# A change to a kernel

A Trainium2 kernel in raw Bass. Each change is traced through the code before it is run; then its result is given, and at the end why.

## The inputs

The reference program's inputs, by name, type and shape:

~~~text
L0_attn_hidden_states: float32 [1, 2048, 128]
L0_attn_Wi: float32 [128, 128]
L0_attn_Wg: float32 [128, 128]
L0_attn_Wo: float32 [128, 128]
L0_attn_A_diag: float32 [128]
L0_attn_B_param: float32 [128, 128, 2]
L0_attn_C_param: float32 [128, 128, 2]
L0_attn_D: float32 [128]
L0_attn_dt: float32 [128]
L0_attn_norm_weight: float32 [128]
L0_ffn_Wg: float32 [128, 128]
L0_ffn_bg: float32 [128]
L0_ffn_We: float32 [8, 128, 128]
L0_ffn_be: float32 [8, 128]
L1_attn_W_qkv: float32 [128, 384]
L1_attn_b_qkv: float32 [384]
L1_attn_W_o: float32 [128, 128]
L1_attn_b_o: float32 [128]
L1_ffn_Wqkv: float32 [6, 128, 3072]
L1_ffn_q_scale: float32 [6, 64]
L1_ffn_k_scale: float32 [6, 64]
L1_ffn_Wo: float32 [6, 1024, 128]
L1_ffn_ln_g: float32 [6, 128]
L1_ffn_ln_b: float32 [6, 128]
L1_ffn_W1: float32 [6, 128, 682]
L1_ffn_b1: float32 [6, 682]
L1_ffn_W2: float32 [6, 341, 128]
L1_ffn_b2: float32 [6, 128]
~~~

## The kernel

This version passes the check below. Parts that the changes do not touch are left out, as marked.

~~~python
import concourse.bass as bass
import concourse.mybir as mybir
from contextlib import ExitStack
from types import SimpleNamespace
fp32, bf16, u32 = mybir.dt.float32, mybir.dt.bfloat16, mybir.dt.uint32
ACT = mybir.ActivationFunctionType
ALU = mybir.AluOpType
AX = mybir.AxisListType
P = 128
T = 2048
TILES = T // P
BT = 512
BLOCKS = T // BT
DEPTH = 6
HEADS, DH = 16, 64
INNER = HEADS * DH
GROUPS = 4
GW = 4 * DH
WINDOW = 32
PREV = WINDOW
QC = 64
KC = QC + PREV
QK_SCALE = 8.0
INNER2 = int(P * 4 * 2 / 3)
EPS = 1e-5
PRODUCTS = ((0, 0), (0, 1), (1, 0), (0, 2), (2, 0), (1, 1))
KPROD = 8 * len(PRODUCTS)
CONSTS = (("ident", P), ("ones32", P), ("ones_mean", P), ("mask", 2 * 4 * KC), ("causal", 2 * P), ("iota8", 8),
          ("base_tab", 4 * (BT + PREV)))
INPUTS = ('L0_attn_hidden_states', 'L0_attn_Wi', 'L0_attn_Wg', 'L0_attn_Wo', 'L0_attn_A_diag', 'L0_attn_B_param',
# ... lines 31 to 38 stand in the diff
        def _(dve):
            for t in range(TILES):
                dve.bn_stats(r.stats[:, t, :], r.x[:, t, :]).then_inc(sem.stats, 1)
            dve.wait_ge(sem.stats, (k + 1) * TILES)
            for t in range(TILES):
                dve.bn_aggr(r.moments[:, t, :], r.stats[:, t, :]).then_inc(sem.aggregated, 1)
            dve.wait_ge(sem.std_ready, k + 1)
            dve.reciprocal(r.rstd[:, :], r.std[:, :]).then_inc(sem.rstd_ready, 1)
            dve.wait_ge(sem.rstd_ready, k + 1)
            for t in range(TILES):
                dve.tensor_scalar(r.x_norm[:, t, :], r.x[:, t, :], r.moments[:, t, 0:1], r.rstd[:, t:t + 1],
                                  ALU.subtract, ALU.mult).then_inc(sem.x_normed, 1)
        @block.scalar
        def _(act):
            act.wait_ge(sem.aggregated, (k + 1) * TILES)
            act.activation(r.std[:, :], r.moments[:, :, 1], ACT.Sqrt, bias=r.eps[:, 0:1]).then_inc(sem.std_ready, 1)
            for q in range(TILES // 4):
                act.wait_ge(sem.x_transposed, k * 4 + q + 1)
                act.copy(to[:, to_first + q * BT:to_first + (q + 1) * BT], r.banks[q][:, :]).then_inc(sem.x_copied, 1)
        @block.tensor
        def _(pe):
            for t in range(TILES):
                pe.wait_ge(sem.x_normed, k * TILES + t + 1)
                mm = pe.transpose(r.banks[t // 4][:, (t % 4) * P:(t % 4 + 1) * P], r.x_norm[:, t, :], r.ident[:, :])
                if t % 4 == 3:
                    mm.then_inc(sem.x_transposed, 1)
def oscillators(nc, r, sem):
    CH, ST = r.CH, r.ST
    hT, xiT, bu, ys2 = r.hT, r.xiT, r.bu, r.y_osc
    banks = r.banks
    with nc.Block() as block:
        @block.sync
        def _(sp):
            for i, (dst, src) in enumerate(((r.wA[:, 0, :], r.d['L0_attn_Wi']), (r.wA[:, 1, :], r.d['L0_attn_Wg']),
                                            (r.wA[:, 2, :], r.d['L0_attn_Wo']),
                                            (r.bc_raw[:, 0, :], r.d['L0_attn_B_param'].rearrange("p h c -> p (h c)")),
                                            (r.bc_raw[:, 1, :], r.d['L0_attn_C_param'].rearrange("p h c -> p (h c)")))):
                sp.dma_start(dst, src).then_inc(sem.wA_loaded, 16)
            for i, name in enumerate(('L0_attn_A_diag', 'L0_attn_dt', 'L0_attn_D', 'L0_attn_norm_weight')):
                sp.dma_start(r.colsA[:, i:i + 1], r.d[name].rearrange("(p o) -> p o", o=1)).then_inc(sem.colsA_loaded, 16)
        @block.gpsimd
        def _(pool):
            pool.wait_ge(sem.coefs_ready, 6)
            k = 0
            for s in range(r.N_POW - 1):
# ... lines 84 to 86 left out
                pool.tensor_tensor(r.pw_tmp[:, 1:2], m[:, 0:1], m[:, 1:2], ALU.add).then_inc(sem.powered, 1)
# ... lines 88 to 90 left out
                pool.tensor_scalar(nxt[:, 0:2], r.pw_tmp[:, 2:4], r.pw_tmp[:, 0:1], None, ALU.add).then_inc(sem.powered, 1)
# ... lines 92 to 95 left out
        def _(pe):
# ... lines 97 to 118 left out
            for t in range(TILES + 2):
# ... lines 120 to 130 left out
                if 1 <= t <= TILES:
# ... lines 132 to 135 left out
                    pe.transpose(banks[4 + u % 2][:, 0:P], r.gated[:, u % 2, :], r.ident[:, :]).then_inc(sem.o_turned, 1)
# ... lines 137 to 144 left out
        def _(act):
# ... lines 146 to 148 left out
            act.copy(r.wAT[:, 0:2, :].rearrange("p a n -> p (a n)"), banks[4][:, 0:2 * P]).then_inc(sem.wA_ready, 1)
            act.mul(r.wAT[:, 2, :], banks[4][:, 2 * P:3 * P], r.colsA[:, 3:4]).then_inc(sem.wA_ready, 1)
            act.wait_ge(sem.wA_turned, 2)
            act.copy(r.bcT[:, 0:3, :].rearrange("p a n -> p (a n)"), banks[5][:, 0:3 * P]).then_inc(sem.wA_ready, 1)
            act.mul(r.bcT[:, 3, :], banks[5][:, 3 * P:4 * P], -1.0).then_inc(sem.wA_ready, 1)
            for b in range(BLOCKS):
                act.wait_ge(sem.xi_made, b + 1)
                act.copy(xiT[:, b * BT:(b + 1) * BT], banks[b][:, :]).then_inc(sem.xi_copied, 1)
# ... lines 157 to 161 left out
            for t in range(TILES):
# ... lines 163 to 170 left out
                act.copy(r.gatedT[:, t % 2, :], banks[4 + t % 2][:, 0:P]).then_inc(sem.oT_copied, 1)
        @block.vector
        def _(dve):
# ... lines 174 to 181 left out
            link(dve.tensor_scalar(ct[:, 1:2], ct[:, 0:1], 1.0, None, ALU.add))
            link(dve.reciprocal(co[:, 2:3], ct[:, 1:2]))
            link(dve.tensor_scalar(ct[:, 2:3], ca[:, 0:1], 0.0, co[:, 2:3], ALU.max, ALU.mult))
            link(dve.tensor_scalar(ct[:, 3:4], ct[:, 2:3], co[:, 2:3], 1.0, ALU.mult, ALU.add))
# ... lines 186 to 202 left out
            def run(z, y, counter, keep):
                with dve.Fori(0, ST // 4) as j4:
                    for i in range(4):
# ... lines 206 to 209 left out
                        dve.scalar_tensor_tensor(r.drive[:, :, :], y_old, co[:, 1:2], now, ALU.mult, ALU.add).then_inc(counter, 1)
                        dve.wait_ge(counter, done + 1)
                        dve.scalar_tensor_tensor(z, z, co[:, 0:1], r.drive[:, :, :], ALU.mult, ALU.add).then_inc(counter, 1)
                        dve.wait_ge(counter, done + 2)
                        dve.scalar_tensor_tensor(y, z, co[:, 2:3], y_old, ALU.mult, ALU.add).then_inc(counter, 1)
# ... lines 215 to 223 left out
            for s in range(r.LOG_CH):
# ... lines 225 to 229 left out
                dve.scalar_tensor_tensor(dst[:, 0, :, d:CH], zs, g[:, 0:1], src[:, 0, :, d:CH], ALU.mult, ALU.add).then_inc(sem.doubled, 1)
                dve.scalar_tensor_tensor(dst[:, 1, :, d:CH], zs, g[:, 3:4], src[:, 1, :, d:CH], ALU.mult, ALU.add).then_inc(sem.doubled, 1)
                k2 += 3
                dve.wait_ge(sem.doubled, k2)
                dve.scalar_tensor_tensor(dst[:, 0, :, d:CH], ysrc, g[:, 2:3], dst[:, 0, :, d:CH], ALU.mult, ALU.add).then_inc(sem.doubled, 1)
                dve.scalar_tensor_tensor(dst[:, 1, :, d:CH], ysrc, g[:, 1:2], dst[:, 1, :, d:CH], ALU.mult, ALU.add).then_inc(sem.doubled, 1)
# ... lines 236 to 244 left out
            for t in range(TILES + 2):
                if t < TILES:
# ... lines 247 to 251 left out
                    dve.tensor_tensor(r.gated[:, t % 2, :], banks[t % 4][:, 0:P], r.silu[:, :], ALU.mult).then_inc(sem.o_gated, 1)
# ... lines 253 to 256 left out
    with nc.Block() as block:
        @block.scalar
        def _(act):
            act.activation(r.std[:, :], r.o_ss[:, :], ACT.Sqrt, bias=r.eps[:, 0:1], scale=1.0 / P).then_inc(sem.o_std, 1)
        @block.vector
        def _(dve):
# ... lines 263 to 265 left out
            for t in range(TILES):
                dve.scalar_tensor_tensor(r.x[:, t, :], r.a_out[:, t, :], r.rstd[:, t:t + 1], r.x[:, t, :], ALU.mult, ALU.add)
def experts(nc, r, sem):
    hT, banks = r.hT, r.banks
    with nc.Block() as block:
# ... lines 271 to 294 left out
        def _(dve):
            for t in range(TILES + 1):
# ... lines 297 to 317 left out
                if t >= 1:
                    u = t - 1
                    dve.wait_ge(sem.experts_scaled, u + 1)
                    dve.tensor_reduce(r.moe[:, u % 2, :], r.scaled_exp[:, u % 2, :, :].rearrange("p e f -> p f e"), AX.X, ALU.add
                                      ).then_inc(sem.experts_summed, 1)
                    dve.wait_ge(sem.experts_summed, u + 1)
                    dve.tensor_tensor(r.x[:, u, :], r.x[:, u, :], r.moe[:, u % 2, :], ALU.add).then_inc(sem.moe_added, 1)
        @block.scalar
        def _(act):
            for t in range(TILES):
# ... lines 328 to 332 left out
                act.activation(r.junk[:, :], banks[p][:, 0:P], ACT.Exp, bias=r.top_neg[:, p, :], accum_out=r.router_sum[:, p, :]
# ... lines 334 to 342 left out
def causal_projections(nc, r, sem):
    hT, banks = r.hT, r.banks
    with nc.Block() as block:
# ... lines 346 to 375 left out
        def _(dve):
            dve.wait_ge(sem.wC_loaded, 96)
            for s in range(2):
                for b in range(BLOCKS):
                    dve.wait_ge(sem.qkC_made, s * BLOCKS + b + 1)
                    dve.tensor_scalar(r.qkf[:, s, b * BT:(b + 1) * BT], banks[4 * s + b][:, :], r.cols_bqk[:, s:s + 1],
                                      8 ** -0.5 if s == 0 else 1.0, ALU.add, ALU.mult).then_inc(sem.qkC_read, 1)
# ... lines 383 to 395 left out
        def _(act):
            act.wait_ge(sem.v_cleared, 2)
            for q in range(4):
                act.wait_ge(sem.vC_made, q + 1)
                for j in range(4):
                    act.copy(r.v_aug[:, 4 * q + j, :, 0:8], banks[q][:, j * P:(j + 1) * P].rearrange("p (h d) -> p h d", d=8)
# ... lines 402 to 413 left out
    banks = r.banks
# ... lines 415 to 607 left out
def causal_output(nc, r, sem):
    banks = r.banks
    with nc.Block() as block:
# ... lines 611 to 625 left out
        def _(act):
            for t in range(TILES):
# ... lines 628 to 630 left out
                act.copy(r.aC_T[:, t % 2, :], banks[t % 2][:, 0:P]).then_inc(sem.aC_copied, 1)
        @block.vector
        def _(dve):
            for t in range(TILES):
                dve.wait_ge(sem.c_out, t + 1)
                dve.tensor_tensor(r.x[:, t, :], r.x[:, t, :], banks[2 + t % 2][:, 0:P], ALU.add).then_inc(sem.c_added, 1)
def windowed_attention(nc, L, r, sem):
    ys, raw_q, raw_k, squares = r.ys, r.raw_q, r.raw_k, r.squares
# ... lines 639 to 641 left out
    with nc.Block() as block:
        @block.sync
        def _(sp):
            lay = bass.ds(L, 1)
            sp.dma_start(r.wo[:, :, :], r.d_wo[lay].rearrange("l (c p) n -> p (l c) n", p=P)).then_inc(sem.ffn_loaded, 16)
            sp.dma_start(r.w1[:, :], r.d_w1[lay].rearrange("l p n -> p (l n)")).then_inc(sem.ffn_loaded, 16)
            sp.dma_start(r.w2[:, 0:2, :], r.d_w2[lay, 0:2 * P].rearrange("l (c p) n -> p (l c) n", p=P)).then_inc(sem.ffn_loaded, 16)
            sp.dma_start(r.w2[0:INNER2 - 2 * P, 2, :], r.d_w2[lay, 2 * P:INNER2].rearrange("l p n -> p (l n)")).then_inc(sem.ffn_loaded, 16)
            with sp.Fori(0, GROUPS) as g:
                n = L * GROUPS + g
                sp.wait_ge(sem.weights_copied, n * 3)
                for s in range(3):
                    sp.dma_start(r.w_stage[:, s, :],
                                 r.d_wqkv[lay, :, bass.ds(g * GW + s * INNER, GW)].rearrange("l p n -> p (l n)")
                                 ).then_inc(sem.weights_loaded, 16)
        @block.tensor
        def _(pe):
            with pe.Fori(0, GROUPS) as g:
                n = L * GROUPS + g
# ... lines 661 to 666 left out
                def project(b):
                    tokens = slice(PREV + b * BT, PREV + (b + 1) * BT)
# ... lines 669 to 728 left out
                    turn(b, 0)
                    for a in range(1, 4):
                        turn(b, a)
                        attend(b, a - 1)
                    attend(b, 3)
        @block.scalar
        def _(act):
            with act.Fori(0, GROUPS) as g:
                n = L * GROUPS + g
                def copy_raw(b, u):
                    if u == 0:
                        act.wait_ge(sem.multiplied, at(n, 8, b, 0))
                        act.wait_ge(sem.tail_copied, at(n, 2, b, 0))
                    act.wait_ge(sem.work_written, at(n, 10, b, u + 1))
                    to = raw_q[:, u, :] if u < 2 else raw_k[:, u - 2, PREV:]
                    act.copy(to, work[u % 2][:, :]).then_inc(sem.work_read, 1)
                def square(b, u):
                    act.wait_ge(sem.work_read, at(n, 10, b, u + 1))
                    src = raw_q[:, u, :] if u < 2 else raw_k[:, u - 2, PREV:]
                    act.activation(squares[:, u, :], src, ACT.Square).then_inc(sem.squared, 1)
                def copy_v(b, v):
                    act.wait_ge(sem.work_written, at(n, 10, b, 5 + v))
                    act.copy(r.v_win[0:KC, b % 2, 2 * v:2 * v + 2, :].rearrange("p c n -> p (c n)"),
                             work[v % 2][0:KC, :]).then_inc(sem.work_read, 1)
                def inverse_norms(b):
                    act.wait_ge(sem.rotated, at(n, 4, b, 0))
                    act.wait_ge(sem.tail_copied, at(n, 2, b, 0))
                    to = (r.inv_q[:, :], r.inv_k[:, PREV:])
                    for s in range(2):
                        act.wait_ge(sem.work_written, at(n, 10, b, 9 + s))
                        act.activation(to[s], work[s][:, :], ACT.Ln, bias=r.tiny[:, 0:1],
                                       scale=float(2 ** 20)).then_inc(sem.work_read, 1)
                    for s in range(2):
                        act.wait_ge(sem.work_read, at(n, 10, b, 9 + s))
                        act.activation(to[s], to[s], ACT.Exp, bias=r.half_shift[:, 0:1], scale=-0.5
                                       ).then_inc(sem.inverted_norms, 1)
                def exponentials(b, a):
                    act.wait_ge(sem.neg_max_ready, at(n, 4, b, a + 1))
                    for j in range(4):
                        e = act.activation(r.probs[:, a, j * KC:(j + 1) * KC], scores[a][:, j * KC:(j + 1) * KC], ACT.Exp,
                                           bias=r.neg_max[:, a, j:j + 1], scale=QK_SCALE,
                                           accum_out=r.sums[:, a, j:j + 1])
# ... lines 771 to 777 stand in the diff
                    copy_raw(0, u)
                for u in range(4):
                    square(0, u)
                for v in range(4):
                    copy_v(0, v)
                inverse_norms(0)
                for b in range(BLOCKS):
                    more = b + 1 < BLOCKS
                    exponentials(b, 0)
                    exponentials(b, 1)
                    if more:
                        copy_raw(b + 1, 0)
                        copy_raw(b + 1, 1)
                    exponentials(b, 2)
                    if more:
                        copy_raw(b + 1, 2)
                        copy_raw(b + 1, 3)
                    exponentials(b, 3)
                    if more:
                        for u in range(4):
                            square(b + 1, u)
                        for v in range(4):
                            copy_v(b + 1, v)
                        inverse_norms(b + 1)
                    copy_out(b, 0)
                    copy_out(b, 1)
        @block.vector
        def _(dve):
            dve.memset(raw_k[:, :, 0:PREV], 0.0).then_inc(sem.tables_ready, 1)
            dve.memset(r.inv_k[:, 0:PREV], 0.0).then_inc(sem.tables_ready, 1)
            lay = bass.ds(L, 1)
            for s, (tab, col) in enumerate(((0, 0), (1, 1), (0, 1), (1, 0))):
                dve.tensor_scalar(r.tab_q[:, s, :], r.base_tab[:, tab, PREV:], r.qk_scale[:, lay, col], None, ALU.mult
# ... lines 811 to 820 stand in the diff
                    for s in range(2):
                        dve.tensor_copy(r.w_qk[:, 2 * s:2 * s + 2, :].rearrange("p h (a d) -> p h a d", a=4),
                                        r.w_stage[:, s, :].rearrange("p (a h d) -> p h a d", a=4, h=2)
                                        ).then_inc(sem.weights_copied, 1)
                    dve.tensor_copy(r.w_v[:, :], r.w_stage[:, 2, :]).then_inc(sem.weights_copied, 1)
                def multiply(b):
                    dve.wait_ge(sem.summed, at(n, 4, b, 0))
                    for s, plane in enumerate((0, 1, 1, 0)):
                        dve.wait_ge(sem.work_read, at(n, 10, b, plane + 1))
                        dve.tensor_tensor(r.prod_q[:, s, :], raw_q[:, plane, :], r.tab_q[:, s, :], ALU.mult
                                          ).then_inc(sem.multiplied, 1)
                    dve.wait_ge(sem.tail_copied, at(n, 2, b, 0))
                    for s, plane in enumerate((0, 1, 1, 0)):
                        dve.wait_ge(sem.work_read, at(n, 10, b, plane + 3))
                        dve.tensor_tensor(r.prod_k[:, s, :], raw_k[:, plane, :], r.tab_k[:, s, :], ALU.mult
                                          ).then_inc(sem.multiplied, 1)
                def finish_rotation(b):
                    dve.wait_ge(sem.inverted_norms, at(n, 2, b, 2))
                    dve.wait_ge(sem.tail_copied, at(n, 2, b, 0))
                    for half in range(2):
                        dve.wait_ge(sem.summed, at(n, 4, b, half + 1))
                        dve.scalar_tensor_tensor(r.rot_q[:, half, :], r.inv_q[:, :], 1e12,
                                                 r.prod_q[:, 2 * half, :], ALU.min, ALU.mult).then_inc(sem.rotated, 1)
                    for half in range(2):
                        dve.wait_ge(sem.summed, at(n, 4, b, half + 3))
                        dve.scalar_tensor_tensor(r.rot_k[:, half, :], r.inv_k[:, :], 1e12,
                                                 r.prod_k[:, 2 * half, :], ALU.min, ALU.mult).then_inc(sem.rotated, 1)
                def maximum(b, a):
                    dve.wait_ge(sem.scored, at(n, 4, b, a + 1))
                    dve.tensor_reduce(r.row_max[:, a, :], scores[a][:, 0:4 * KC].rearrange("p (j k) -> p j k", j=4),
                                      AX.X, ALU.max).then_inc(sem.max_ready, 1)
                    dve.wait_ge(sem.max_ready, at(n, 4, b, a + 1))
                    dve.tensor_scalar(r.neg_max[:, a, :], r.row_max[:, a, :], -QK_SCALE, None, ALU.mult
                                      ).then_inc(sem.neg_max_ready, 1)
                def invert_sums(b, a):
                    dve.wait_ge(sem.exponentiated, at(n, 4, b, a + 1))
                    dve.reciprocal(r.inv_sums[:, a, :], r.sums[:, a, :]).then_inc(sem.sums_inverted, 1)
                def copy_turned(b, a):
                    dve.wait_ge(sem.turned, at(n, 4, b, a + 1))
                    if a >= 2:
                        dve.wait_ge(sem.attended, at(n, 4, b, a - 1))
                    else:
                        dve.wait_ge(sem.attended, at(n, 4, b, 0))
                    dve.tensor_copy(r.turned_sb[0:KC, a % 2, :], pt_ps[0:KC, :]).then_inc(sem.turned_copied, 1)
                take_weights()
                multiply(0)
                finish_rotation(0)
                for b in range(BLOCKS):
                    for a in range(4):
                        maximum(b, a)
                    invert_sums(b, 0)
                    invert_sums(b, 1)
                    if b + 1 < BLOCKS:
                        multiply(b + 1)
                    invert_sums(b, 2)
                    invert_sums(b, 3)
                    for a in range(4):
                        copy_turned(b, a)
                    if b + 1 < BLOCKS:
                        finish_rotation(b + 1)
        @block.gpsimd
        def _(pool):
            with pool.Fori(0, GROUPS) as g:
                n = L * GROUPS + g
                def sum_products(b):
                    for x, prod in enumerate((r.prod_q, r.prod_k)):
                        for half, op in ((0, ALU.subtract), (1, ALU.add)):
                            pool.wait_ge(sem.multiplied, at(n, 8, b, 4 * x + 2 * half + 2))
                            pool.tensor_tensor(prod[:, 2 * half, :], prod[:, 2 * half, :], prod[:, 2 * half + 1, :], op
                                               ).then_inc(sem.summed, 1)
# ... lines 891 to 904 stand in the diff
                    pool.tensor_tensor(probs, probs, r.inv_sums[:, a, :].unsqueeze(2).to_broadcast([P, 4, KC]), ALU.mult
                                       ).then_inc(sem.normalised, 1)
                sum_products(0)
                copy_tails(0)
                for b in range(BLOCKS):
                    for a in range(4):
                        normalise(b, a)
                    if b + 1 < BLOCKS:
                        sum_products(b + 1)
                        copy_tails(b + 1)
def output_and_ffn(nc, L, r, sem):
    banks = r.banks
    y = r.y
    lay = bass.ds(L, 1)
    MID = ((0, P), (P, P), (2 * P, INNER2 - 2 * P))
    def at(per_block, b, k):
        return L * (BLOCKS * per_block) + (b * per_block + k)
    with nc.Block() as block:
        def moments(pe, b):
            pe.wait_ge(sem.ffn_shifted, at(2, b, 2))
            pe.matmul(banks[2 + b % 2][:, :], r.ones_mean[:, :], r.shifted[:, b % 2, :], start=True, stop=True
                      ).then_inc(sem.mean_made, 1)
            pe.wait_ge(sem.centred_squared, at(1, b, 1))
            if b >= 2:
                pe.wait_ge(sem.logged, at(1, b, -1))
            pe.matmul(banks[4 + b % 2][:, :], r.ones_mean[:, :], r.centred_sq[:, b % 2, :], start=True, stop=True
                      ).then_inc(sem.variance_made, 1)
        def down(pe, b):
            pe.wait_ge(sem.gate_applied, at(3, b, 3))
            if b >= 1:
                pe.wait_ge(sem.ffn_added, at(1, b, 0))
            for m, (first, size) in enumerate(MID):
                mm = pe.matmul(banks[6][:, :], r.w2[0:size, m, :], r.inner[0:size, b % 2, m, :], start=m == 0, stop=m == 2)
            mm.then_inc(sem.ffn_made, 1)
        @block.tensor
        def _(pe):
            pe.wait_ge(sem.ffn_loaded, L * 64 + 64)
            for b in range(BLOCKS):
                cols = slice(b * BT, (b + 1) * BT)
                if b >= 2:
                    pe.wait_ge(sem.residual_added, at(1, b, -1))
                for c in range(8):
# ... lines 947 to 951 left out
            for b in range(BLOCKS):
# ... lines 953 to 957 left out
                for m, (first, size) in enumerate(MID):
                    for gate in (1, 0):
                        u = 6 * b + 2 * m + (1 - gate)
                        if b >= 1 and gate:
                            pe.wait_ge(sem.gated, at(3, b, m - 2))
                        elif b >= 1:
                            pe.wait_ge(sem.gate_applied, at(3, b, m - 2))
                        bank = banks[2 * m + gate]
                        pe.matmul(bank[0:size, :], r.w1[:, gate * INNER2 + first:gate * INNER2 + first + size],
                                  r.normed[:, b, :], start=True, stop=True).then_inc(sem.gate_made if gate else sem.value_made, 1)
                if b >= 1:
                    down(pe, b - 1)
            down(pe, BLOCKS - 1)
        def add_ffn(dve, b):
            cols = slice(1 + b * BT, 1 + (b + 1) * BT)
            dve.wait_ge(sem.ffn_made, at(1, b, 1))
            dve.scalar_tensor_tensor(y[:, cols], banks[6][:, :], r.b2[:, lay], y[:, cols], ALU.add, ALU.add
                                     ).then_inc(sem.ffn_added, 1)
        @block.vector
        def _(dve):
            for b in range(BLOCKS + 1):
                if b < BLOCKS:
                    cols = slice(1 + b * BT, 1 + (b + 1) * BT)
                    dve.wait_ge(sem.projected_out, at(1, b, 1))
                    dve.tensor_tensor(y[:, cols], banks[b % 2][:, :], y[:, cols], ALU.add).then_inc(sem.residual_added, 1)
                    dve.wait_ge(sem.residual_added, at(1, b, 1))
                    if b >= 2:
                        dve.wait_ge(sem.mean_made, at(1, b, -1))
                    dve.tensor_copy(r.shifted[0:64, b % 2, :], y[0:64, cols]).then_inc(sem.ffn_shifted, 1)
                    dve.tensor_copy(r.shifted[64:128, b % 2, :], y[64:128, b * BT:(b + 1) * BT]).then_inc(sem.ffn_shifted, 1)
                    dve.wait_ge(sem.ffn_shifted, at(2, b, 2))
                    dve.wait_ge(sem.mean_made, at(1, b, 1))
                    dve.tensor_tensor(r.centred[:, b % 2, :], r.shifted[:, b % 2, :], banks[2 + b % 2][:, :], ALU.subtract
                                      ).then_inc(sem.centred, 1)
                if b >= 1:
                    c = b - 1
                    dve.wait_ge(sem.inverse_std, at(1, c, 1))
                    dve.tensor_tensor(r.scaled[:, c % 2, :], r.centred[:, c % 2, :], r.inv_std[:, :], ALU.mult).then_inc(sem.scaled, 1)
                    dve.wait_ge(sem.scaled, at(1, c, 1))
                    dve.tensor_scalar(r.normed[:, c, :], r.scaled[:, c % 2, :], r.ln_gb[:, lay, 0], r.ln_gb[:, lay, 1],
                                      ALU.mult, ALU.add).then_inc(sem.ffn_normed, 1)
            for b in range(BLOCKS):
                for m, (first, size) in enumerate(MID):
                    dve.wait_ge(sem.gated, at(3, b, m + 1))
# ... lines 1002 to 1008 stand in the diff
            add_ffn(dve, BLOCKS - 1)
            dve.wait_ge(sem.ffn_added, at(1, 3, 1))
            dve.tensor_copy(r.ys[0:64, PREV:], y[0:64, 1:]).then_inc(sem.attn_shifted, 1)
# ... lines 1012 to 1017 stand in the diff
                    act.wait_ge(sem.variance_made, at(1, b, -1))
                act.activation(r.centred_sq[:, b % 2, :], r.centred[:, b % 2, :], ACT.Square).then_inc(sem.centred_squared, 1)
                act.wait_ge(sem.variance_made, at(1, b, 1))
                act.activation(r.log_var[:, :], banks[4 + b % 2][:, :], ACT.Ln, bias=r.eps[:, 0:1]).then_inc(sem.logged, 1)
                act.wait_ge(sem.logged, at(1, b, 1))
                if b >= 1:
                    act.wait_ge(sem.scaled, at(1, b, 0))
# ... lines 1025 to 1036 stand in the diff
o_gated oT_copied aT_added o_turned aout_made dt_exp sig_ready colchain coefs_ready state_zeroed osc1 osc2 osc_kept
doubled silu_ready o_std o_rstd
wB_loaded router_exp routed experts_scaled experts_made top_found top_neg index_found expert_found expert_cast
prob_ready selected experts_summed moe_added
wC_loaded parts_ready stacked qkC_made qkC_read vC_made v_cleared vC_copied ones3_set ones_placed
stack_loaded max_split max_placed taken v_taken part_max_done max_scored max_ready_c outputs_taken max_turned
exp_done weights_scored acc_copied valued outputs_turned max_reduced max_cut den_inverted
aC_copied aC_turned c_added c_out
ffn_loaded weights_copied weights_loaded work_read work_written squared rotated scored normalised turned_copied
turned out_copied attended multiplied tail_copied inverted_norms neg_max_ready max_ready exponentiated tables_ready
# ... lines 1047 to 1053 stand in the diff
        r = SimpleNamespace()
        sem = SimpleNamespace(**{name: ctx.enter_context(nc.semaphore(name)) for name in SEMAPHORES})
        def sb(name, shape, dt=fp32, within=None):
            return (within or ctx).enter_context(nc.sbuf_tensor(name, shape, dt))
        psum = ctx.enter_context(nc.psum_tensor("psum", [P, 8, BT], fp32))
        r.banks = [psum[:, i, :] for i in range(8)]
        r.pairs = [psum[:, 0:2, :], psum[:, 2:4, :]]
        r.d = ins
        r.x = sb("x", [P, TILES, P])
        r.ident = sb("ident", [P, P])
        r.ones32 = sb("ones32", [P, P])
        r.ones_mean = sb("ones_mean", [P, P])
        r.iota8 = sb("iota8", [P, 8])
        r.ident_bf = sb("ident_bf", [P, P], bf16)
        r.mask_bf = sb("mask_bf", [P, 2, 4 * KC], bf16)
        r.causal_bf = sb("causal_bf", [P, 2, P], bf16)
        r.ones_row = sb("ones_row", [1, P])
        r.eps = sb("eps", [P, 1])
        r.tiny = sb("tiny", [P, 1])
        r.half_shift = sb("half_shift", [P, 1])
        r.stats = sb("stats", [P, TILES, 6])
        r.moments = sb("moments", [P, TILES, 2])
        r.std = sb("std", [P, TILES])
        r.rstd = sb("rstd", [P, TILES])
        r.base_tab = sb("base_tab", [P, 4, BT + PREV])
        first = {}
        k = 0
        for name, cols in CONSTS:
            first[name] = k
            k += cols
        with ExitStack() as own:
            mask_f = sb("mask_f", [P, 2, 4 * KC], within=own)
            causal_f = sb("causal_f", [P, 2, P], within=own)
            with nc.Block() as block:
                @block.sync
                def _(sp):
                    sp.dma_start(r.x[:, :, :], ins['L0_attn_hidden_states'].rearrange("o (t p) c -> p (o t) c", p=P)).then_inc(sem.x_loaded, 16)
                    for name, to in (("ident", r.ident[:, :]), ("ones32", r.ones32[:, :]), ("ones_mean", r.ones_mean[:, :]),
                                     ("mask", mask_f[:, :, :].rearrange("p a n -> p (a n)")),
                                     ("causal", causal_f[:, :, :].rearrange("p a n -> p (a n)")), ("iota8", r.iota8[:, :]),
                                     ("base_tab", r.base_tab[:, :, :].rearrange("p a n -> p (a n)"))):
                        n = dict(CONSTS)[name]
                        sp.dma_start(to, const[:, first[name]:first[name] + n]).then_inc(sem.consts_loaded, 16)
                    sp.wait_ge(sem.x_loaded, 16)
                @block.vector
                def _(dve):
# ... lines 1100 to 1103 left out
                    dve.wait_ge(sem.consts_loaded, 16 * len(CONSTS))
# ... lines 1105 to 1107 left out
        with ExitStack() as own:
            r.x_norm = sb("x_norm", [P, TILES, P], within=own)
            r.hT = sb("hT", [P, T], within=own)
            with ExitStack() as a:
# ... lines 1112 to 1133 left out
                r.gated = sb("gated", [P, 2, P], within=a)
# ... lines 1135 to 1154 left out
                r.moe = sb("moe", [P, 2, P], within=b)
                normalise_and_transpose(nc, r, sem, 1, r.hT, 0)
                experts(nc, r, sem)
            with ExitStack() as c:
                d_stack = nc.dram_tensor("stacks", (2, HEADS, len(PRODUCTS), 8, T), bf16, kind="Internal").ap()
                r.d_stack = d_stack
                r.woC = sb("woC", [P, P], within=c)
                r.row_bo = sb("row_bo", [1, P], within=c)
                r.v_aug = sb("v_aug", [P, TILES, HEADS, 32], within=c)
                r.part_max = sb("part_max", [P, 4, TILES, BLOCKS], within=c)
                r.k_next = sb("k_next", [KPROD + 3, 4, T], bf16, within=c)
                r.ones3 = sb("ones3", [3, 4 * T], bf16, within=c)
                r.attn_tok = sb("attn_tok", [P, TILES, P], within=c)
                r.aC_T = sb("aC_T", [P, 2, P], within=c)
                normalise_and_transpose(nc, r, sem, 2, r.hT, 0)
                with ExitStack() as proj:
                    r.wqkvC = sb("wqkvC", [P, 3 * P], within=proj)
                    r.cols_bqk = sb("cols_bqk", [P, 2], within=proj)
                    r.row_bv = sb("row_bv", [1, P], within=proj)
                    r.qkf = sb("qkf", [P, 2, T], within=proj)
                    r.rest = sb("rest", [P, T], within=proj)
                    r.parts = sb("parts", [P, 2, 3, T], bf16, within=proj)
                    causal_projections(nc, r, sem)
                with ExitStack() as att:
                    r.q_next = sb("q_next", [KPROD + 3, 4, T], bf16, within=att)
                    r.q_now = sb("q_now", [KPROD + 3, 4, T], bf16, within=att)
                    r.k_now = sb("k_now", [KPROD + 3, 4, T], bf16, within=att)
                    r.v_now = sb("v_now", [P, TILES, 4, 32], within=att)
                    r.weights = sb("weights", [P, 2, 2, BT], within=att)
                    r.max_c = sb("max_c", [P, 4 * TILES], within=att)
                    r.neg_max_c = sb("neg_max_c", [P, P], within=att)
                    r.max_rows = sb("max_rows", [4 * TILES, 2, P], within=att)
                    r.max_parts = sb("max_parts", [4 * TILES, 3, P], bf16, within=att)
                    r.acc_sb = sb("acc_sb", [P, BT], within=att)
                    r.inv_den = sb("inv_den", [P, 4, 4], within=att)
                    causal_attention(nc, r, sem)
                causal_output(nc, r, sem)
        r.y = sb("y", [P, 1 + T])
        with ExitStack() as d:
            r.ys = sb("ys", [P, PREV + T], within=d)
            r.attn = sb("attn", [P, 8, T], within=d)
            r.wo = sb("wo", [P, 8, P], within=d)
# ... lines 1197 to 1202 stand in the diff
            r.d_wqkv, r.d_wo, r.d_w1, r.d_w2 = (ins['L1_ffn_' + w] for w in ('Wqkv', 'Wo', 'W1', 'W2'))
            with ExitStack() as own:
                r.x_norm = sb("x_norm_d", [P, TILES, P], within=own)
                normalise_and_transpose(nc, r, sem, 3, r.y, 1)
            with nc.Block() as block:
                @block.sync
                def _(sp):
                  with nc.allow_non_contiguous_dma(reason="columns of parameters, a few thousand elements"):
                    for h in range(2):
                        for a in range(4):
                            rows = slice(32 * a, 32 * a + 32)
                            for s, name in enumerate(('L1_ffn_q_scale', 'L1_ffn_k_scale')):
                                sp.dma_start(r.qk_scale[rows, :, 2 * s + h],
                                             ins[name][:, 32 * h:32 * h + 32].rearrange("l d -> d l")).then_inc(sem.small_loaded, 16)
                    for i, name in enumerate(('L1_ffn_ln_g', 'L1_ffn_ln_b')):
                        sp.dma_start(r.ln_gb[:, :, i], ins[name].rearrange("l d -> d l")).then_inc(sem.small_loaded, 16)
                    sp.dma_start(r.b2[:, :], ins['L1_ffn_b2'].rearrange("l d -> d l")).then_inc(sem.small_loaded, 16)
                    for h in range(2):
                        for m in range(3):
                            size = min(P, INNER2 - m * P)
                            f = h * INNER2 + m * P
                            sp.dma_start(r.b1[0:size, :, 3 * h + m], ins['L1_ffn_b1'][:, f:f + size].rearrange("l d -> d l")).then_inc(sem.small_loaded, 16)
                    sp.wait_ge(sem.small_loaded, 16 * (16 + 3 + 6))
                @block.vector
# ... lines 1227 to 1232 stand in the diff
            layers(nc, r, sem, sb)
        with ExitStack() as own:
            out_sb = sb("out_sb", [P, TILES, P], within=own)
            with nc.Block() as block:
                @block.tensor
                def _(pe):
                    for t in range(TILES):
                        mm = pe.transpose(r.banks[t // 4][:, (t % 4) * P:(t % 4 + 1) * P], r.y[:, 1 + t * P:1 + (t + 1) * P], r.ident[:, :])
                        if t % 4 == 3:
                            mm.then_inc(sem.y_turned, 1)
                @block.vector
                def _(dve):
                    for q in range(4):
                        dve.wait_ge(sem.y_turned, q + 1)
                        dve.tensor_tensor(out_sb[:, 4 * q:4 * q + 4, :].rearrange("p t c -> p (t c)"),
                                          r.x[:, 4 * q:4 * q + 4, :].rearrange("p t c -> p (t c)"), r.banks[q][:, :], ALU.add
                                          ).then_inc(sem.out_summed, 1)
                @block.sync
                def _(sp):
                    to = out.rearrange("o (t p) c -> p (o t) c", p=P)
                    for q in range(4):
                        sp.wait_ge(sem.out_summed, q + 1)
                        sp.dma_start(to[:, 4 * q:4 * q + 4, :], out_sb[:, 4 * q:4 * q + 4, :]).then_inc(sem.out_stored, 16)
                    sp.wait_ge(sem.out_stored, 64)
LN_2_10 = 6.931471805599453
def layers(nc, r, sem, sb):
    r.work_ps = [r.banks[4], r.banks[5]]
    r.scores_ps = r.banks[0:4]
    r.pt_ps, r.out_ps = r.banks[6], r.banks[7]
    with nc.Fori(0, DEPTH) as L:
        with ExitStack() as a:
            r.w_stage = sb("w_stage", [P, 3, GW], within=a)
            r.w_qk = sb("w_qk", [P, 4, P], within=a)
            r.w_v = sb("w_v", [P, GW], within=a)
            r.tab_q = sb("tab_q", [P, 4, BT], within=a)
            r.tab_k = sb("tab_k", [P, 4, BT + PREV], within=a)
            r.raw_q = sb("raw_q", [P, 2, BT], within=a)
            r.raw_k = sb("raw_k", [P, 2, BT + PREV], within=a)
            r.squares = sb("squares", [P, 4, BT], within=a)
            r.inv_q = sb("inv_q", [P, BT], within=a)
            r.inv_k = sb("inv_k", [P, BT + PREV], within=a)
            r.prod_q = sb("prod_q", [P, 4, BT], within=a)
            r.prod_k = sb("prod_k", [P, 4, BT + PREV], within=a)
            r.rot_q = sb("rot_q", [P, 2, BT], within=a)
            r.rot_k = sb("rot_k", [P, 2, BT + PREV], within=a)
# ... lines 1278 to 1284 left out
            windowed_attention(nc, L, r, sem)
        with ExitStack() as f:
# ... lines 1287 to 1294 left out
            r.inner = sb("inner", [P, 2, 3, BT], within=f)
            output_and_ffn(nc, L, r, sem)
def constants():
# ... lines 1298 to 1303 left out
    key = np.arange(KC)[None, :] - PREV
# ... lines 1305 to 1307 left out
    first = later.copy()
    first[:QC, :PREV] = -1e30
# ... lines 1310 to 1314 left out
    pos = np.arange(-PREV, BT, dtype=np.float64)[None, :]
# ... lines 1316 to 1336 left out
~~~

## The check

Each version is built for the chip and then run in the instruction-level simulator with its race detector on. The run must end, and the outputs must be finite and agree with the reference within bounds. A version can fail by a data race, a semaphore race, a deadlock, NaN or inf, wrong values, a read of memory that it has not written, or a refusal by the build. The simulator fills memory that was never written with NaN and refuses most reads of bytes that still belong to an earlier tile.

## Change 1, to the kernel above

~~~diff
--- before.py
+++ after.py
@@ -31,8 +31,6 @@
           'L0_attn_C_param', 'L0_attn_D', 'L0_attn_dt', 'L0_attn_norm_weight', 'L0_ffn_Wg', 'L0_ffn_bg', 'L0_ffn_We',
           'L0_ffn_be', 'L1_attn_W_qkv', 'L1_attn_b_qkv', 'L1_attn_W_o', 'L1_attn_b_o', 'L1_ffn_Wqkv', 'L1_ffn_q_scale',
           'L1_ffn_k_scale', 'L1_ffn_Wo', 'L1_ffn_ln_g', 'L1_ffn_ln_b', 'L1_ffn_W1', 'L1_ffn_b1', 'L1_ffn_W2', 'L1_ffn_b2')
-def stand_alone(engine, sem):
-    engine.wait_ge(sem.consts_loaded, 16)
 def normalise_and_transpose(nc, r, sem, k, to, to_first):
     with nc.Block() as block:
         @block.vector
@@ -771,7 +769,6 @@
                     e.then_inc(sem.exponentiated, 1)
                 def copy_out(b, pair):
                     act.wait_ge(sem.attended, at(n, 4, b, 2 * pair + 2))
-                    stand_alone(act, sem)
                     act.copy(r.attn[:, bass.ds(g * 2 + pair, 1), b * BT:(b + 1) * BT].rearrange("p c n -> p (c n)"),
                              out_ps[:, :]).then_inc(sem.out_copied, 1)
                 for u in range(4):
@@ -811,10 +808,9 @@
                                   ).then_inc(sem.tables_ready, 1)
                 dve.tensor_scalar(r.tab_k[:, s, :], r.base_tab[:, 2 + tab, :], r.qk_scale[:, lay, 2 + col], None, ALU.mult
                                   ).then_inc(sem.tables_ready, 1)
-            dve.wait_ge(sem.tables_ready, L * 10 + 10)
-            stand_alone(dve, sem)
             with dve.Fori(0, GROUPS) as g:
                 n = L * GROUPS + g
+                dve.wait_ge(sem.tables_ready, L * 10 + 10)
                 def take_weights():
                     dve.wait_ge(sem.weights_loaded, n * 48 + 48)
                     dve.wait_ge(sem.work_read, at(n, 10, 0, 0))
@@ -891,14 +887,12 @@
                 def copy_tails(b):
                     pool.wait_ge(sem.multiplied, at(n, 8, b, 8))
                     pool.wait_ge(sem.work_read, at(n, 10, b, 4))
-                    stand_alone(pool, sem)
-                    pool.tensor_copy(raw_k[:, :, 0:PREV], raw_k[:, :, BT:BT + PREV]
-                                     ).then_inc(sem.tail_copied, 1)
+                    tail = raw_k[:, :, BT:BT + PREV]
+                    pool.tensor_tensor(raw_k[:, :, 0:PREV], tail, r.zeros[:, :, :], ALU.add).then_inc(sem.tail_copied, 1)
                     pool.wait_ge(sem.inverted_norms, at(n, 2, b, 2))
                     pool.wait_ge(sem.rotated, at(n, 4, b, 4))
-                    stand_alone(pool, sem)
-                    pool.tensor_copy(r.inv_k[:, 0:PREV], r.inv_k[:, BT:BT + PREV]
-                                     ).then_inc(sem.tail_copied, 1)
+                    tail = r.inv_k[:, BT:BT + PREV]
+                    pool.tensor_tensor(r.inv_k[:, 0:PREV], tail, r.zeros[:, 0, :], ALU.add).then_inc(sem.tail_copied, 1)
                 def normalise(b, a):
                     pool.wait_ge(sem.sums_inverted, at(n, 4, b, a + 1))
                     probs = r.probs[:, a, :].rearrange("p (j k) -> p j k", j=4)
@@ -1002,7 +996,7 @@
                     dve.wait_ge(sem.value_made, at(3, b, m + 1))
                     if b >= 2:
                         dve.wait_ge(sem.ffn_made, at(1, b, -1))
-                    dve.scalar_tensor_tensor(r.inner[0:size, b % 2, m, :], banks[2 * m][0:size, :], r.b1[0:size, lay, m],
+                    dve.scalar_tensor_tensor(r.inner[0:size, b % 2, m, :], banks[2 * m][0:size, :], r.b1_now[0:size, m:m + 1],
                                              r.gate[0:size, m, :], ALU.add, ALU.mult).then_inc(sem.gate_applied, 1)
                 if b >= 1:
                     add_ffn(dve, b - 1)
@@ -1012,6 +1006,7 @@
             dve.tensor_copy(r.ys[64:128, PREV:], y[64:128, 0:T]).then_inc(sem.attn_shifted, 1)
         @block.scalar
         def _(act):
+            act.copy(r.b1_now[:, :], r.b1[:, lay, :].rearrange("p l n -> p (l n)")).then_inc(sem.b1_copied, 1)
             for b in range(BLOCKS):
                 act.wait_ge(sem.centred, at(1, b, 1))
                 if b >= 2:
@@ -1025,12 +1020,13 @@
                 act.activation(r.inv_std[:, :], r.log_var[:, :], ACT.Exp, scale=-0.5).then_inc(sem.inverse_std, 1)
             for b in range(BLOCKS):
                 for m, (first, size) in enumerate(MID):
+                    if b == 0 and m == 0:
+                        act.wait_ge(sem.b1_copied, L + 1)
                     act.wait_ge(sem.gate_made, at(3, b, m + 1))
                     if b >= 1:
                         act.wait_ge(sem.gate_applied, at(3, b, m - 2))
-                    stand_alone(act, sem)
                     act.activation(r.gate[0:size, m, :], banks[2 * m + 1][0:size, :], ACT.Gelu,
-                                   bias=r.b1[0:size, lay, 3 + m]).then_inc(sem.gated, 1)
+                                   bias=r.b1_now[0:size, 3 + m:4 + m]).then_inc(sem.gated, 1)
 SEMAPHORES = """consts_loaded x_loaded consts_cast small_loaded cleared
 stats aggregated std_ready rstd_ready x_normed x_transposed x_copied
 wA_loaded colsA_loaded powered wA_turned bc_split wA_ready xi_made xi_copied bu_made bu_copied diag_ready og_made
@@ -1047,7 +1043,7 @@
 summed sums_inverted
 residual_added projected_out ffn_normed gated gate_applied gate_made value_made ffn_shifted mean_made
 centred_squared variance_made ffn_added ffn_made centred inverse_std scaled attn_shifted logged
-y_turned out_summed out_stored y_shifted""".split()
+b1_copied y_turned out_summed out_stored y_shifted""".split()
 def program(nc, ins, const, out):
     ctx = ExitStack()
     with ctx:
@@ -1197,6 +1193,8 @@
             r.w1 = sb("w1", [P, 2 * INNER2], within=d)
             r.w2 = sb("w2", [P, 3, P], within=d)
             r.b1 = sb("b1", [P, DEPTH, 6], within=d)
+            r.zeros = sb("zeros", [P, 2, PREV], within=d)
+            r.b1_now = sb("b1_now", [P, 6], within=d)
             r.b2 = sb("b2", [P, DEPTH], within=d)
             r.ln_gb = sb("ln_gb", [P, DEPTH, 2], within=d)
             r.qk_scale = sb("qk_scale", [P, DEPTH, 4], within=d)
@@ -1227,6 +1225,7 @@
                 def _(dve):
                     dve.memset(r.y[:, 0:1], 0.0).then_inc(sem.cleared, 1)
                     dve.memset(r.ys[:, 0:PREV], 0.0)
+                    dve.memset(r.zeros[:, :, :], 0.0)
                     dve.wait_ge(sem.cleared, 1)
                     dve.tensor_copy(r.ys[0:64, PREV:], r.y[0:64, 1:]).then_inc(sem.y_shifted, 1)
                     dve.tensor_copy(r.ys[64:128, PREV:], r.y[64:128, 0:T]).then_inc(sem.y_shifted, 1)
~~~

### Trace

1. The diff, hunk by hunk.
- `stand_alone`, a wait on `consts_loaded` for 16, is deleted.
- `copy_out` (ACT) loses that wait in front of the copy from `out_ps` to `r.attn`.
- In the DVE part of `windowed_attention`, the `tables_ready` wait moves inside the group loop and `stand_alone` goes.
- `copy_tails` (Pool): two `tensor_copy` instructions become `tensor_tensor` adds with `r.zeros`, and two `stand_alone` calls go.
- In `output_and_ffn`, the DVE's `b1` scalar becomes `r.b1_now[0:size, m:m + 1]`.
- ACT gains a copy of `r.b1[:, lay, :]` into `r.b1_now`, incrementing `b1_copied`.
- The Gelu waits for `b1_copied` at `L + 1` once and takes its bias from `b1_now`; its `stand_alone` goes.
- `SEMAPHORES` gains `b1_copied`; `zeros` `[P, 2, 32]` and `b1_now` `[P, 6]` are allocated; `zeros` is memset by DVE.

2. Does a deleted `stand_alone` carry an order? It waits for `consts_loaded >= 16`. The vector engine already waited for `16 * len(CONSTS)` = 112 in the first block, so the value was 112 long before and nothing decrements it. In `copy_out` the real guard stays: `act.wait_ge(sem.attended, at(n, 4, b, 2 * pair + 2))`. In `copy_tails` the waits on `multiplied`, `work_read`, `inverted_norms` and `rotated` all stay. In the Gelu, `gate_made` and `gate_applied` stay. No data order is lost.

3. The moved wait: `dve.wait_ge(sem.tables_ready, L * 10 + 10)`. Per layer there are two memsets and four passes of two `tensor_scalar`, so 2 + 8 = 10 increments. For L = 0 the value is 10 and the target is 10 in each of the four groups; for L = 5 it is 60 against 60. The first consumer, `multiply(0)`, follows it in the loop. The wait is met on trips 1 to 4 alike, and no increment falls between them, so it stays sound.

4. The tails: is `tensor_tensor` legal on Pool? All operands are SBUF fp32. The first has output `raw_k[:, :, 0:32]`, input `raw_k[:, :, 512:544]` and `zeros[:, :, :]`, each `[128, 2, 32]`. The second has `[128, 32]` three times. Output and input columns are disjoint, and x + 0 keeps the values. Each still increments `tail_copied` once, so `at(n, 2, b, ..)` stays at two per block. As a GpSimd instruction with SBUF reads it may be held off by the vector engine's port use, which costs time only.

5. Who writes `zeros`? `dve.memset(r.zeros[:, :, :], 0.0)` has no increment, but the first Pool read lies in a later `nc.Block()`. The existing `dve.memset(r.ys[:, 0:PREV], 0.0)` stands on the same footing, though that alone proves nothing. The `Block` boundary's semantics are not printed; the later `wait_ge(sem.cleared, 1)` does not cover the `zeros` memset. However, DVE itself runs later instructions that Pool transitively waits on: `multiplied`, incremented by DVE in the later block, precedes every tail. Vector queues are strict FIFO and many instructions intervene, so no stale read is expected here.

6. Ordering of `b1_now`. ACT copies first, incrementing `b1_copied` to L + 1. Before b = 0, m = 0 it waits for L + 1; later Gelus follow on the same engine. DVE reads `r.b1_now[0:size, m:m + 1]` after `dve.wait_ge(sem.gated, at(3, b, m + 1))`, and `gated` is raised by a Gelu that ran after the wait. So the read follows the write. For the overwrite at layer 1, the last DVE read of layer 0 precedes `ffn_added` and the block's end, with a whole attention block between. Shape: `r.b1[:, lay, :]` with `lay = bass.ds(L, 1)` is `[128, 1, 6]`, rearranged to `[128, 6]`, which matches the output.

7. Who writes the bytes that this copy reads? The source takes all 128 partitions and all 6 columns of layer L. The loader is `sp.dma_start(r.b1[0:size, :, 3 * h + m], ...)` with `size = min(P, INNER2 - m * P)`. `INNER2 = int(128 * 4 * 2 / 3)` = 341.
- m = 0: size = min(128, 341) = 128, columns 0 and 3 full.
- m = 1: size = min(128, 213) = 128, columns 1 and 4 full.
- m = 2: size = min(128, 85) = 85, so columns 2 and 5 are written only on partitions 0 to 84.

Partitions 85 to 127 of columns 2 and 5, for every layer, get no DMA.

8. Does another line fill them? `b1` is allocated inside `with ExitStack() as d`. The vector block before `layers` is wholly in the diff at its start: memsets of `y[:, 0:1]`, `ys[:, 0:PREV]` and now `zeros`, then the `ys` copies. No printed memset names `b1`. The left-out lines 1100 to 1107 run before `b1` exists. The lines left out of `output_and_ffn` are in the tensor engine's part, which cannot write SBUF; 1278 to 1294 lie where buffers are allocated.

9. Did the old code read them? Its reads were `r.b1[0:size, lay, m]` and `r.b1[0:size, lay, 3 + m]`, with size 85 for m = 2. Those stop at partition 84, so the kernel passed. The new `act.copy(r.b1_now[:, :], r.b1[:, lay, :]...)` has no such limit: 43 partitions × 2 columns are read unwritten at L = 0, on every schedule. The range was allocated after earlier scopes were closed, so those bytes are either the NaN fill or another buffer's leftovers; either is an unwritten read for `b1`.

10. Would the garbage reach an output? Later readers use `b1_now[0:size, ...]` with size 85, so columns 2 and 5 beyond partition 84 are never consumed. The values would therefore be harmless on silicon, and the failure is the read itself rather than wrong numbers.

11. Remaining places: `zeros` adds 256 bytes and `b1_now` 24 per partition, so growth is small. `copy_out` keeps a register-held output offset right after a register-valued wait; DVE's `add_ffn` has that shape too, and the Trainium skill does not say more about ACT here.

12. Weighing: orders and counts hold. The certain fault is step 9's, in the first instruction of ACT in `output_and_ffn` at layer 0. The forecast is a refused read of bytes of `b1` that were never written; a NaN report for the same bytes is the nearest alternative.

Verdict before the run: it reads memory that it has not written, or goes out of bounds (chance of passing: 8 in 100).

### Result

The version read memory that it had not written, or went out of bounds.

~~~text
RuntimeError: Attempt to read data for sbuf tensor b1 (id: 96) accessed memory that's potentially conflicting with
  - attn_tok (line 1053, 
~~~

## Trying a fix

Steps 7 to 9 found it. The message names b1 (id 96); attn_tok and line 1053 belong to its conflict list, which is cut. A repair can copy only loaded partitions: 128, 128 and 85 for each column pair. A b1 memset would need ordering before the DMAs.

~~~diff
--- before.py
+++ after.py
@@ -1007,5 +1007,7 @@
         @block.scalar
         def _(act):
-            act.copy(r.b1_now[:, :], r.b1[:, lay, :].rearrange("p l n -> p (l n)")).then_inc(sem.b1_copied, 1)
+            for m, (first, size) in enumerate(MID):
+                for col in (m, 3 + m):
+                    act.copy(r.b1_now[0:size, col:col + 1], r.b1[0:size, lay, col]).then_inc(sem.b1_copied, 1)
             for b in range(BLOCKS):
                 act.wait_ge(sem.centred, at(1, b, 1))
@@ -1022,5 +1024,5 @@
                 for m, (first, size) in enumerate(MID):
                     if b == 0 and m == 0:
-                        act.wait_ge(sem.b1_copied, L + 1)
+                        act.wait_ge(sem.b1_copied, L * 6 + 6)
                     act.wait_ge(sem.gate_made, at(3, b, m + 1))
                     if b >= 1:
~~~

Each copy now covers exactly the partitions that the loader wrote and the later readers use. Six copies per layer bring `b1_copied` to `L * 6 + 6`, which the first Gelu waits for, so `gated` still orders the vector reads. No space is added. The new risks are the `[size, 1]` source view, already used as a scalar and bias by the passing kernel, and some fault in later code that this early stop hid. Both look small. Chance of passing: 90 in 100.

The patched version passed the check.

The run confirms that copying each column only on its loaded partitions removes the refused read; the patched version was not run on a chip. The patch cures the fault: `b1_now` still holds the layer's biases, and every later reader's `0:size` lies within the copied part. It gives up the single copy for six per layer, and the new target `L * 6 + 6` fits that count. No other printed place needs the same mend.

## Why change 1 failed

The rule that decides the case, the refusal of bytes that still belong to an earlier tile, comes from the check and the message. Before the change, the `0:size` limit on both bias reads protected these lines.

On a chip the stale values would stay in `b1_now` beyond partition 84 of columns 2 and 5, which the printed readers do not use, so only the checker objects (not run).

The trace in hindsight. The forecast was right. Step 7 decided it, with size 85 for `m` = 2, and step 9 set the full-height copy against the old `0:size` reads. Step 11 is false: "DVE's `add_ffn` has that shape too", said of a register-held output offset. There `cols` is a fixed Python slice, and the register picks only the operand `r.b2[:, lay]`. Step 8 partly guessed about the left-out lines 1278 to 1294. Step 9 left open NaN fill or leftovers; the message points to leftovers and names `attn_tok` first in a conflict list that is cut. Step 5's `zeros` memset without an increment also stands in the patched version, ordered before the Pool reads by their waits on `multiplied`.

To carry over. When a change copies a whole buffer that was read in slices before, compare the extent of each load, the last partial chunk above all, with the copy's full partitions and columns.
